# A change to a kernel

A Trainium2 kernel in Tile for eight cores. Each change is traced through the code before it is run; then its result is given, and at the end why.

## The inputs

From the reference program:

~~~python
kernel_name = 'mk_adj_ffn_d1_adj_r2_54eb05'
~~~

The reference program's inputs, by name, type and shape, before any split over the cores:

~~~text
x: bfloat16 [1354, 256]
adj: bfloat16 [1354, 1354]
L0_gnn_Wq: bfloat16 [256, 2048]
L0_gnn_Wk: bfloat16 [256, 2048]
L0_gnn_Wv: bfloat16 [256, 2048]
L0_gnn_Wout: bfloat16 [2048, 256]
L0_ffn_Wg: bfloat16 [256, 8]
L0_ffn_bg: bfloat16 [8]
L0_ffn_W1: bfloat16 [8, 256, 1024]
L0_ffn_b1: bfloat16 [8, 1024]
L0_ffn_W2: bfloat16 [8, 1024, 256]
L0_ffn_b2: bfloat16 [8, 256]
~~~

## The kernel

This version passes the check below.

~~~python
import concourse.bass as bass
from concourse import mybir
BF = mybir.dt.bfloat16
F32 = mybir.dt.float32
ALU = mybir.AluOpType
ACTF = mybir.ActivationFunctionType
AX = mybir.AxisListType
ET = mybir.EngineType
N = 1354
D = 256
T = 170
MT = 11
NQ = 8 * T
KW = 1366
TS = (96, 74)
T0 = (0, 96)
EPS = 1e-5
def input_shard_spec():
    return {"L0_gnn_Wout": (("core_a", "core_b", "hbm"), None)}
def kernel(tc, ins, outs):
    nc = tc.nc
    groups = [list(range(8))]
    x, adj = ins["x"], ins["adj"]
    out = outs[0]
    pid = nc.partition_id()
    s0 = pid * 169 + pid // 4
    off = 6 - (pid % 4) * 2
    with (
        tc.sbuf_pool(name="const", bufs=1) as cst,
        tc.sbuf_pool(name="regA", bufs=1) as ra,
        tc.sbuf_pool(name="regB", bufs=1) as rb,
        tc.sbuf_pool(name="wff", bufs=1) as wf,
        tc.sbuf_pool(name="sm", bufs=1) as sm,
        tc.psum_pool(name="ps", bufs=1) as psp,
        tc.manual_schedule(engines={ET.PE, ET.Activation, ET.DVE, ET.SP, ET.Pool}),
    ):
        count = [0]
        def ptile(shape, dt, bank):
            count[0] += 1
            return psp.tile(shape, dt, name=f"ps{count[0]}", offset=2048 * bank)
        idb = cst.tile([128, 128], BF, name="idb")
        idf = cst.tile([128, 128], F32, name="idf")
        for t in (idb, idf):
            nc.gpsimd.memset(t[:], 0.0)
            nc.gpsimd.affine_select(out=t[:], in_=t[:], pattern=[[-1, 128]], compare_op=ALU.not_equal,
                                    fill=1.0, base=0, channel_multiplier=1)
        iot = cst.tile([128, 8], F32, name="iot")
        nc.gpsimd.iota(iot[:], pattern=[[1, 8]], base=0, channel_multiplier=0, allow_small_or_imprecise_dtypes=True)
        nhalf = cst.tile([128, 2], F32, name="nhalf")
        nc.vector.memset(nhalf[:], -0.5)
        onesf = cst.tile([1, 128], F32, name="onesf")
        nc.vector.memset(onesf[:], 1.0)
        scr = cst.tile([1, 8], F32, name="scr")
        nc.vector.memset(scr[:], 0.0)
        z16 = cst.tile([128, 176], BF, name="z16")
        nc.vector.memset(z16[:], 0.0)
        z10 = cst.tile([80, TS[1]], BF, name="z10")
        nc.vector.memset(z10[:], 0.0)
        wqkv = [ra.tile([128, 2, 2048], BF, name="w" + "qkv"[i], offset=8192 * i) for i in range(3)]
        nms = ["L0_gnn_Wq", "L0_gnn_Wk", "L0_gnn_Wv"]
        def load_w(eng, i, k):
            eng.dma_start(out=wqkv[i][:, k, :], in_=ins[nms[i]][128 * k : 128 * k + 128, :])
        wj = cst.tile([128, 512], BF, name="wj")
        nc.vector.memset(wj[:], 0.0)
        load_w(nc.scalar, 0, 0)
        nc.scalar.activation(out=scr[:, 0:1], in_=scr[:, 1:2], func=ACTF.Exp)
        xt = [sm.tile([TS[i], D], BF, name=f"x{i}") for i in range(2)]
        for i in range(2):
            nc.sync.dma_start(out=xt[i][:], in_=x[bass.ds(s0 + T0[i], TS[i]), :])
        adjS = rb.tile([86, 2, 1408], BF, name="adjS", offset=3 * 5504)
        AR = (86, 84)
        for h in range(2):
            nc.sync.dma_start(out=adjS[0 : AR[h], h, 0:N], in_=adj[bass.ds(s0 + 86 * h, AR[h]), :])
        load_w(nc.sync, 0, 1)
        for i in (1, 2):
            for k in range(2):
                load_w(nc.sync, i, k)
        wo = cst.tile([128, 2, D], BF, name="wo")
        nc.sync.dma_start(out=wo[:], in_=ins["L0_gnn_Wout"].rearrange("(k p) d -> p k d", p=128))
        wg = cst.tile([128, 2, 8], BF, name="wg")
        nc.sync.dma_start(out=wg[:], in_=ins["L0_ffn_Wg"].rearrange("(k p) e -> p k e", p=128))
        b1n = cst.tile([64, 128], BF, name="b1n")
        nc.sync.dma_start(out=b1n[:], in_=ins["L0_ffn_b1"].rearrange("e (f p) -> (e f) p", p=128))
        b2s = cst.tile([8, D], BF, name="b2s")
        nc.sync.dma_start(out=b2s[:], in_=ins["L0_ffn_b2"][:, :])
        bgs = cst.tile([1, 8], BF, name="bgs")
        nc.sync.dma_start(out=bgs[:], in_=ins["L0_ffn_bg"].rearrange("(o e) -> o e", o=1))
        qkv = [[rb.tile([128, KW], BF, name="qkv"[i] + f"T{dh}", offset=5504 * i + 2752 * dh) for dh in range(2)] for i in range(3)]
        qT, kT, vT = qkv
        vo = cst.tile([128, MT, D + 1], BF, name="vo")
        nc.gpsimd.memset(adjS[:, :, N:1408], 0.0)
        for dh in range(2):
            nc.gpsimd.memset(kT[dh][:, 1348:KW], 0.0)
        nc.gpsimd.memset(vo[:, :, D : D + 1], 1.0)
        nc.gpsimd.memset(vo[64:128, 10, 0:D], 0.0)
        ve1 = sm.tile([128, 2], F32, name="ve1")
        nc.vector.memset(ve1[:], 1.0)
        rs1 = sm.tile([128, 2], F32, name="rs1")
        mv1 = []
        for i, p in enumerate(TS):
            st = sm.tile([p, 6], F32, name=f"st{i}")
            nc.vector.bn_stats(out=st[:], in_=xt[i][:])
            mv = sm.tile([p, 2], F32, name=f"mv{i}")
            nc.vector.bn_aggr(out=mv[:], in_=st[:])
            nc.vector.tensor_scalar(out=ve1[:p, i : i + 1], in0=mv[:, 1:2], scalar1=EPS, scalar2=None, op0=ALU.add)
            mv1.append(mv)
        nc.gpsimd.tensor_tensor(out=rs1[:], in0=ve1[:], in1=nhalf[:], op=ALU.pow)
        with nc.allow_low_precision("0/1 selection"):
            nc.vector.tensor_reduce(out=z16[:, 80:96], in_=idb[:].rearrange("k (r a) -> k a r", a=16), axis=AX.X, op=ALU.add)
            nc.vector.tensor_reduce(out=z10[:, 64:74], in_=idb[0:80, 0:80].rearrange("k (r a) -> k a r", a=10), axis=AX.X, op=ALU.add)
        xn1 = []
        for i, p in enumerate(TS):
            xn = sm.tile([p, D], BF, name=f"xn{i}")
            nc.vector.tensor_scalar(out=xn[:], in0=xt[i][:], scalar1=mv1[i][:, 0:1], scalar2=rs1[:p, i : i + 1], op0=ALU.subtract, op1=ALU.mult)
            xn1.append(xn)
        amx = sm.tile([86, 2], F32, name="amx")
        junk = sm.tile([86, N], BF, name="junk")
        for h in range(2):
            nc.scalar.activation(out=junk[0 : AR[h], :], in_=adjS[0 : AR[h], h, 0:N], func=ACTF.Abs, accum_out=amx[0 : AR[h], h : h + 1])
        gown = sm.tile([128, MT, T], BF, name="gown")
        gall = sm.tile([128, 8, MT * T], BF, name="gall")
        xnT = cst.tile([128, 2, T], BF, name="xnT")
        def xn_transpose(i):
            p = TS[i]
            pt = ptile([128, 2, 96], BF, 6 + i)
            for k in range(2):
                nc.tensor.transpose(out=pt[:, k, :p], in_=xn1[i][:, 128 * k : 128 * k + 128], identity=idb[:p, :p])
            nc.vector.tensor_copy(xnT[:, :, T0[i] : T0[i] + p], pt[:, :, :p])
        def adj_transpose(lo, hi, bank):
            pt = ptile([128, 6, T], BF, bank)
            for m in range(lo, hi):
                for h in range(2):
                    nc.tensor.transpose(out=pt[:, m - lo, 86 * h : 86 * h + AR[h]], in_=adjS[0 : AR[h], h, 128 * m : 128 * m + 128],
                                        identity=idb[: AR[h], : AR[h]])
            ge = sm.tile([128, 6, T], BF, name=f"ge{lo}")
            nc.scalar.activation(out=ge[:, : hi - lo, :], in_=pt[:, : hi - lo, :], func=ACTF.Exp, scale=2.0)
            nc.vector.scalar_tensor_tensor(out=gown[:, lo:hi, :], in0=pt[:, : hi - lo, :], scalar=0.0, in1=ge[:, : hi - lo, :],
                                           op0=ALU.not_equal, op1=ALU.mult)
        wps = ptile([128, 512], F32, 5)
        for _ in range(9):
            nc.tensor.matmul(wps[:], lhsT=wj[:, 0:128], rhs=wj[:], start=True, stop=True)
        xn_transpose(0)
        xn_transpose(1)
        for h in range(2):
            nc.vector.tensor_scalar(out=adjS[0 : AR[h], h, N : N + 1], in0=amx[0 : AR[h], h : h + 1], scalar1=0.0, scalar2=None, op0=ALU.is_equal)
        adj_transpose(0, 6, 4)
        adj_transpose(6, 11, 3)
        osb = sm.tile([128, 10, D], BF, name="osb")
        osl = sm.tile([80, D], BF, name="osl")
        rcv = [sm.tile([128, 4, D], BF, name="rcv0"), sm.tile([128, 2, D], BF, name="rcv3"), sm.tile([128, 4, D], BF, name="rcv1"), sm.tile([80, D], BF, name="rcv2")]
        fin = [sm.tile([TS[i], D], BF, name=f"fin{i}") for i in range(2)]
        fall = [sm.tile([TS[i], 8, D], BF, name=f"fall{i}") for i in range(2)]
        with tc.collective(replica_groups=groups, shared_outs=[gall[:]] + [t[:] for t in rcv + fall], sems=7) as cc:
            inc = cc.remote_dma_broadcast_einops(gall[:], gown[:].rearrange("p m t -> p (m t)"), remote_sem=cc.sems[0], repeat="R p f -> S p R f")
            gtrig = cc.last_trigger
            cc.wait_inc(cc.sems[0], inc, acquire=[gall[:]])
            w1 = [wf.tile([128, 2, 1024], BF, name=f"w1_{e}") for e in range(8)]
            w2 = [wf.tile([128, 8, D], BF, name=f"w2_{e}") for e in range(8)]
            for e in range(8):
                ld = nc.sync.dma_start(out=w1[e][:], in_=ins["L0_ffn_W1"][e].rearrange("(k p) f -> p k f", p=128))
                if e == 0:
                    tc.add_manual_dep(ld.ins, gtrig.ins.name, mybir.DependencyInfo(mybir.DependencyClass.Sync, mybir.DependencyReason.DATA), reason="after the broadcast")
                nc.sync.dma_start(out=w2[e][:], in_=ins["L0_ffn_W2"][e].rearrange("(f p) d -> p f d", p=128))
            def project(ps, i, dh, c0, c1):
                for c in range(c0, c1):
                    for k in range(2):
                        o = 512 * (c // 3 - c0 // 3) + (c % 3) * T
                        nc.tensor.matmul(ps[:, o : o + T], lhsT=wqkv[i][:, k, 256 * c + 128 * dh : 256 * c + 128 * dh + 128],
                                         rhs=xnT[:, k, :], start=(k == 0), stop=(k == 1))
            def shifted(i, dh):
                return qkv[i][dh][:, bass.ds(off, 1360)].rearrange("p (n c) -> p c n", c=8)
            for i in range(2):
                for dh in range(2):
                    ps = ptile([128, 1536], F32, 3 * dh)
                    project(ps, i, dh, 0, 8)
                    cp = nc.vector.tensor_copy if dh else nc.scalar.copy
                    dst = shifted(i, dh)
                    cp(dst[:, 0:6, :].rearrange("p (b c) n -> p b c n", b=2),
                       ps[:, 0:1024].rearrange("p (b x) -> p b x", b=2)[:, :, 0:510].rearrange("p b (c n) -> p b c n", c=3))
                    cp(dst[:, 6:8, :], ps[:, 1024:1364].rearrange("p (c n) -> p c n", c=2))
            def v_unit(u):
                dh, b = u // 3, u % 3
                c0, c1 = 3 * b, min(3 * b + 3, 8)
                ps = ptile([128, 512], F32, 6 + u % 2)
                project(ps, 2, dh, c0, c1)
                nc.vector.tensor_copy(shifted(2, dh)[:, c0:c1, :], ps[:, 0 : (c1 - c0) * T].rearrange("p (c n) -> p c n", n=T))
            def vo_unit(u):
                ps = ptile([128, 2, D], F32, 6 + u % 2)
                ms = [m for m in (2 * u, 2 * u + 1) if m < MT]
                for i, m in enumerate(ms):
                    p = 128 if m < 10 else 74
                    for dh in range(2):
                        nc.tensor.matmul(ps[:p, i, :], lhsT=vT[dh][:, 6 + 128 * m : 6 + 128 * m + p], rhs=wo[:, dh, :],
                                         start=(dh == 0), stop=(dh == 1))
                p = 128 if u < 5 else 74
                nc.vector.tensor_copy(vo[:p, ms[0] : ms[-1] + 1, 0:D], ps[:p, 0 : len(ms), :])
            g4 = gall[:].rearrange("p r (m t) -> p r m t", t=T)
            PT = []
            def scores(m):
                p = 128 if m < 10 else 75
                ps = ptile([128, 1536], F32, 3 * (m % 2))
                for dh in range(2):
                    for n0 in (0, 512, 1024):
                        n1 = min(n0 + 512, N)
                        nc.tensor.matmul(ps[:p, n0:n1], lhsT=kT[dh][:, 6 + 128 * m : 6 + 128 * m + p], rhs=qT[dh][:, 6 + n0 : 6 + n1],
                                         start=(dh == 0), stop=(dh == 1))
                pt = ra.tile([128, NQ], BF, name=f"P{m}", offset=2752 * m)
                main = pt[:p, 0:1280].rearrange("p (j h r a) -> p h r j a", j=10, h=2, r=4)
                last = pt[:p, 1280:NQ].rearrange("p (h r a) -> p h r a", h=2, r=4)
                src = ps[:p, 0:N].rearrange("p (h x) -> p h x", h=2)[:, :, 0:676].rearrange("p h (r t) -> p h r t", t=169)
                srl = ps[:p, 160 : 160 + N].rearrange("p (h x) -> p h x", h=2)[:, :, 0:676].rearrange("p h (r t) -> p h r t", t=169)
                nc.scalar.activation(out=main, in_=src[:, :, :, 0:160].rearrange("p h r (j a) -> p h r j a", a=16), func=ACTF.Exp, scale=1.0 / 16)
                nc.scalar.activation(out=last, in_=srl[:, :, :, 0:10], func=ACTF.Exp, scale=1.0 / 16)
                PT.append(pt)
            def times_adj(m):
                p = 128 if m < 10 else 75
                pt = PT[m]
                mj = pt[:p, 0:1280].rearrange("p (j r a) -> p j r a", j=10, r=8)
                nc.vector.tensor_tensor(out=mj, in0=mj, in1=g4[:p, :, m, 0:160].rearrange("p r (j a) -> p j r a", a=16), op=ALU.mult)
                lj = pt[:p, 1280:NQ].rearrange("p (r a) -> p r a", r=8)
                nc.vector.tensor_tensor(out=lj, in0=lj, in1=g4[:p, :, m, 160:170], op=ALU.mult)
            v_unit(0)
            v_unit(1)
            for m in range(4):
                scores(m)
                v_unit(2 + m)
            scores(4)
            vo_unit(0)
            scores(5)
            vo_unit(1)
            scores(6)
            vo_unit(2)
            scores(7)
            vo_unit(3)
            times_adj(0)
            times_adj(1)
            scores(8)
            vo_unit(4)
            times_adj(2)
            times_adj(3)
            scores(9)
            vo_unit(5)
            times_adj(4)
            times_adj(5)
            scores(10)
            for m in range(6, MT):
                times_adj(m)
            wgf = cst.tile([128, 2, 8], F32, name="wgf")
            nc.vector.tensor_copy(wgf[:], wg[:])
            bgf = cst.tile([1, 8], F32, name="bgf")
            nc.vector.tensor_copy(bgf[:], bgs[:])
            b1T = cst.tile([128, 64], F32, name="b1T")
            b1p = ptile([128, 64], BF, 7)
            nc.tensor.transpose(out=b1p[:], in_=b1n[:], identity=idb[:64, :64])
            nc.vector.tensor_copy(b1T[:], b1p[:])
            nc.scalar.activation(out=scr[:, 2:3], in_=scr[:, 1:2], func=ACTF.Gelu)
            rc = cst.tile([128, MT], F32, name="rc")
            def attend(j):
                a = 16 if j < 10 else 10
                ps = ptile([128, D + 1], F32, j % 4)
                for m in range(MT):
                    p = 128 if m < 10 else 75
                    nc.tensor.matmul(ps[: 8 * a, :], lhsT=PT[m][:p, 128 * j : 128 * j + 8 * a], rhs=vo[:p, m, :],
                                     start=(m == 0), stop=(m == MT - 1))
                nc.vector.reciprocal(rc[: 8 * a, j : j + 1], ps[: 8 * a, D : D + 1])
                dst = osb[:, j, :] if j < 10 else osl[:]
                nc.scalar.mul(dst, ps[: 8 * a, 0:D], rc[: 8 * a, j : j + 1])
            def send(i, dst, src):
                inc = cc.remote_dma_broadcast_einops(dst, src, remote_sem=cc.sems[i], rearrange="R (S a) f -> S (R a) f")
                cc.wait_inc(cc.sems[i], inc, acquire=[dst])
            x2T = [cst.tile([128, 2, TS[i]], BF, name=f"x2T{i}") for i in range(2)]
            x2Tf = [cst.tile([128, 2, TS[i]], F32, name=f"x2Tf{i}") for i in range(2)]
            wbc = [cst.tile([128, 8, TS[i]], BF, name=f"wbc{i}") for i in range(2)]
            wT = [cst.tile([8, TS[i]], BF, name=f"wT{i}") for i in range(2)]
            base, xn2 = [None, None], [None, None]
            x1s, mvs, rss = [None, None], [None, None], [None, None]
            def head_sum(i):
                p = TS[i]
                ps = ptile([128, D], F32, 4)
                tiles = [(rcv[0], 4), (rcv[1], 2)] if i == 0 else [(rcv[2], 4)]
                j = 0
                for rt, nj in tiles:
                    for jj in range(nj):
                        nc.tensor.matmul(ps[:p, :], lhsT=z16[:, 80 - 16 * j : 80 - 16 * j + p], rhs=rt[:, jj, :], start=(j == 0), stop=(i == 0 and j == 5))
                        j += 1
                if i == 1:
                    nc.tensor.matmul(ps[:p, :], lhsT=z10[:, :], rhs=rcv[3][:], start=False, stop=True)
                x1 = sm.tile([p, D], F32, name=f"x1{i}")
                nc.vector.tensor_tensor(out=x1[:], in0=ps[:p, :], in1=xt[i][:], op=ALU.add)
                st = sm.tile([p, 6], F32, name=f"st2{i}")
                nc.vector.bn_stats(out=st[:], in_=x1[:])
                mv = sm.tile([p, 2], F32, name=f"mv2{i}")
                nc.vector.bn_aggr(out=mv[:], in_=st[:])
                ve = sm.tile([p, 1], F32, name=f"ve2{i}")
                nc.vector.tensor_scalar(out=ve[:], in0=mv[:, 1:2], scalar1=EPS, scalar2=None, op0=ALU.add)
                rs = sm.tile([p, 1], F32, name=f"rs2{i}")
                nc.gpsimd.tensor_tensor(out=rs[:], in0=ve[:], in1=nhalf[:p, 0:1], op=ALU.pow)
                x1s[i], mvs[i], rss[i] = x1, mv, rs
            def normalise(i):
                p = TS[i]
                xn = sm.tile([p, D], F32, name=f"xm{i}")
                nc.vector.tensor_scalar(out=xn[:], in0=x1s[i][:], scalar1=mvs[i][:, 0:1], scalar2=rss[i][:], op0=ALU.subtract, op1=ALU.mult)
                b = sm.tile([p, D], F32, name=f"base{i}")
                nc.gpsimd.tensor_tensor(out=b[:], in0=x1s[i][:], in1=xn[:], op=ALU.add)
                base[i], xn2[i] = b, xn
            def tok_transpose(i):
                p = TS[i]
                pt = ptile([128, 2, 96], F32, 5)
                for k in range(2):
                    nc.tensor.transpose(out=pt[:, k, :p], in_=xn2[i][:, 128 * k : 128 * k + 128], identity=idf[:p, :p])
                nc.scalar.copy(x2T[i][:], pt[:, :, :p])
                nc.vector.tensor_copy(x2Tf[i][:], pt[:, :, :p])
            gw = [None, None]
            tops = [None, None]
            def gate(i):
                p = TS[i]
                lg = ptile([128, 8], F32, 6)
                for k in range(2):
                    nc.tensor.matmul(lg[:p, :], lhsT=x2Tf[i][:, k, :], rhs=wgf[:, k, :], start=(k == 0), stop=False)
                nc.tensor.matmul(lg[:p, :], lhsT=onesf[:, :p], rhs=bgf[:], start=False, stop=True)
                l = sm.tile([p, 8], F32, name=f"l{i}")
                nc.vector.tensor_copy(l[:], lg[:p, :])
                m8 = sm.tile([p, 8], F32, name=f"m8{i}")
                nc.vector.max(out=m8[:], in_=l[:])
                df = sm.tile([p, 1], F32, name=f"df{i}")
                nc.vector.tensor_tensor(out=df[:], in0=m8[:, 0:1], in1=m8[:, 1:2], op=ALU.subtract)
                th = sm.tile([p, 1], F32, name=f"th{i}")
                nc.scalar.activation(out=th[:], in_=df[:], func=ACTF.Tanh, scale=0.5)
                ix = sm.tile([p, 8], mybir.dt.uint32, name=f"ix{i}")
                nc.vector.max_index(out=ix[:], in_max=m8[:], in_values=l[:])
                ixf = sm.tile([p, 2], F32, name=f"ixf{i}")
                nc.vector.tensor_copy(ixf[:], ix[:, 0:2])
                tops[i] = (th, ixf)
            def gate_weights(i):
                p = TS[i]
                th, ixf = tops[i]
                w12 = sm.tile([p, 2], F32, name=f"w12{i}")
                nc.vector.tensor_scalar(out=w12[:, 0:1], in0=th[:], scalar1=0.5, scalar2=0.5, op0=ALU.mult, op1=ALU.add)
                nc.vector.tensor_scalar(out=w12[:, 1:2], in0=th[:], scalar1=-0.5, scalar2=0.5, op0=ALU.mult, op1=ALU.add)
                wa = sm.tile([p, 8], F32, name=f"wa{i}")
                nc.vector.tensor_scalar(out=wa[:], in0=iot[:p, :], scalar1=ixf[:, 0:1], scalar2=w12[:, 0:1], op0=ALU.is_equal, op1=ALU.mult)
                wb = sm.tile([p, 8], F32, name=f"wb{i}")
                nc.vector.tensor_scalar(out=wb[:], in0=iot[:p, :], scalar1=ixf[:, 1:2], scalar2=w12[:, 1:2], op0=ALU.is_equal, op1=ALU.mult)
                w = sm.tile([p, 8], BF, name=f"gw{i}")
                nc.vector.tensor_tensor(out=w[:], in0=wa[:], in1=wb[:], op=ALU.add)
                gw[i] = w
            def gate_bcast(i):
                p = TS[i]
                for q in range(2):
                    pw = ptile([128, 4, 96], F32, 4 + q)
                    for e in range(4):
                        nc.tensor.matmul(pw[:, e, :p], lhsT=gw[i][:, 4 * q + e : 4 * q + e + 1].broadcast_to([p, 128]), rhs=idb[:p, :p], start=True, stop=True)
                    nc.scalar.copy(wbc[i][:, 4 * q : 4 * q + 4, :], pw[:, :, :p])
                pw = ptile([8, 96], BF, 6)
                nc.tensor.transpose(out=pw[:, :p], in_=gw[i][:], identity=idb[:p, :p])
                nc.scalar.copy(wT[i][:], pw[:, :p])
            acc = [None, None]
            hs, hws = {}, {}
            units = [(i, e) for i in range(2) for e in range(8)]
            both = ptile([128, 512], F32, 7)
            def up(u):
                i, e = units[u]
                p = TS[i]
                ps = ptile([128, 2, 512], F32, 2 * (u % 2))
                for f in range(8):
                    for k in range(2):
                        nc.tensor.matmul(ps[:, f // 4, (f % 4) * p : (f % 4) * p + p], lhsT=w1[e][:, k, 128 * f : 128 * f + 128],
                                         rhs=x2T[i][:, k, :], start=(k == 0), stop=(k == 1))
                h = rb.tile([128, 8, 96], BF, name=f"h{u % 2}", offset=1536 * (u % 2), tag=f"h{u % 2}")
                nc.vector.tensor_tensor(out=h[:, :, :p].rearrange("p (b f) t -> p b f t", b=2),
                                        in0=ps[:, :, 0 : 4 * p].rearrange("p b (f t) -> p b f t", f=4),
                                        in1=b1T[:, 8 * e : 8 * e + 8].rearrange("p (b f) -> p b f", b=2).unsqueeze(3).broadcast_to([128, 2, 4, p]), op=ALU.add)
                g = rb.tile([128, 8, 96], BF, name=f"g{u % 2}", offset=1536 * (2 + u % 2), tag=f"g{u % 2}")
                nc.scalar.activation(out=g[:, :, :p], in_=h[:, :, :p], func=ACTF.Gelu)
                hs[u] = g
            def weigh(u):
                i, e = units[u]
                p = TS[i]
                hw = rb.tile([128, 8, 96], BF, name=f"hw{u % 3}", offset=1536 * (4 + u % 3), tag=f"hw{u % 3}")
                nc.vector.tensor_tensor(out=hw[:, :, :p], in0=hs[u][:, :, :p], in1=wbc[i][:, e, :].unsqueeze(1).broadcast_to([128, 8, p]), op=ALU.mult)
                hws[u] = hw
            def down(u):
                i, e = units[u]
                p = TS[i]
                if e == 0:
                    acc[i] = both[:, 192 * i : 192 * i + 192].rearrange("p (k t) -> p k t", k=2)
                for f in range(8):
                    for dh in range(2):
                        nc.tensor.matmul(acc[i][:, dh, :p], lhsT=w2[e][:, f, 128 * dh : 128 * dh + 128], rhs=hws[u][:, f, :p],
                                         start=(e == 0 and f == 0 and dh == 0), stop=(e == 7 and f == 7), skip_group_check=True)
                if e == 0:
                    for dh in range(2):
                        nc.tensor.matmul(acc[i][:, dh, :p], lhsT=b2s[:, 128 * dh : 128 * dh + 128], rhs=wT[i][:], start=False, stop=False, skip_group_check=True)
            def finish(i):
                p = TS[i]
                mo = sm.tile([128, 2, 96], BF, name=f"mo{i}")
                nc.scalar.copy(mo[:, :, :p], acc[i][:, :, :p])
                pt = ptile([96, 2, 128], BF, 6)
                for k in range(2):
                    nc.tensor.transpose(out=pt[:p, k, :], in_=mo[:, k, :p], identity=idb[:, :])
                nc.vector.tensor_tensor(out=fin[i][:], in0=pt[:p].rearrange("p k d -> p (k d)"), in1=base[i][:], op=ALU.add)
                inc = cc.remote_dma_broadcast_einops(fall[i][:].rearrange("p r d -> p r d"), fin[i][:], remote_sem=cc.sems[4 + i], repeat="R p f -> S p R f")
                cc.wait_inc(cc.sems[4 + i], inc, acquire=[fall[i][:]])
                ov = out.rearrange("(h x) d -> h x d", h=2)
                rows = ov[:, 0:676, :].rearrange("h (r t) d -> t h r d", t=169)
                if i == 0:
                    for hf in range(2):
                        nc.sync.dma_start(out=rows[0:p, hf], in_=fall[i][:, 4 * hf : 4 * hf + 4, :])
                else:
                    nc.sync.dma_start(out=rows[96:169, 0], in_=fall[i][0:73, 0:4, :])
                    nc.scalar.dma_start(out=rows[96:169, 1], in_=fall[i][0:73, 4:8, :])
                    nc.sync.dma_start(out=ov[0, 676:677, :], in_=fall[i][73:74, 3, :])
                    nc.scalar.dma_start(out=ov[1, 676:677, :], in_=fall[i][73:74, 7, :])
            def flat(ap):
                return ap.rearrange("p j d -> p (j d)")
            for j in range(4):
                attend(j)
            send(1, flat(rcv[0][:]), flat(osb[:, 0:4, :]))
            attend(4)
            attend(5)
            send(6, flat(rcv[1][:]), flat(osb[:, 4:6, :]))
            attend(6)
            attend(7)
            head_sum(0)
            attend(8)
            normalise(0)
            attend(9)
            send(2, flat(rcv[2][:]), flat(osb[:, 6:10, :]))
            tok_transpose(0)
            attend(10)
            send(3, rcv[3][:], osl[:])
            gate(0)
            up(0)
            gate_weights(0)
            up(1)
            gate_bcast(0)
            up(2)
            weigh(0)
            weigh(1)
            for u in range(3, 18):
                down(u - 3)
                if u < 16:
                    up(u)
                if u < 17:
                    weigh(u - 1)
                if u == 3:
                    head_sum(1)
                if u == 4:
                    normalise(1)
                if u == 5:
                    tok_transpose(1)
                if u == 6:
                    gate(1)
                if u == 7:
                    gate_weights(1)
                if u == 8:
                    gate_bcast(1)
                if u == 11:
                    finish(0)
            down(15)
            finish(1)
~~~

## The check

Each version is built for the chip and then run in the instruction-level simulator with its race detector on. The run must end, and the outputs must be finite and agree with the reference within bounds. A version can fail by a data race, a semaphore race, a deadlock, NaN or inf, wrong values, a read of memory that it has not written, or a refusal by the build. The simulator fills memory that was never written with NaN and refuses most reads of bytes that still belong to an earlier tile. Tile gives a tile its slot at its first write; tiles of one tag take their slots in the order in which the code first writes them, while other ready work may be reordered; a deadlock over slots is found when the kernel is built.

## Change 1, to the kernel above

~~~diff
--- before.py
+++ after.py
@@ -114,9 +114,10 @@
             nc.vector.tensor_scalar(out=xn[:], in0=xt[i][:], scalar1=mv1[i][:, 0:1], scalar2=rs1[:p, i : i + 1], op0=ALU.subtract, op1=ALU.mult)
             xn1.append(xn)
         amx = sm.tile([86, 2], F32, name="amx")
+        nc.vector.memset(amx[:], 0.0)
         junk = sm.tile([86, N], BF, name="junk")
         for h in range(2):
-            nc.scalar.activation(out=junk[0 : AR[h], :], in_=adjS[0 : AR[h], h, 0:N], func=ACTF.Abs, accum_out=amx[0 : AR[h], h : h + 1])
+            nc.scalar.activation(out=junk[0 : AR[h], :], in_=adjS[0 : AR[h], h, 0:N], func=ACTF.Square, scale=1e17, accum_out=amx[0 : AR[h], h : h + 1])
         gown = sm.tile([128, MT, T], BF, name="gown")
         gall = sm.tile([128, 8, MT * T], BF, name="gall")
         xnT = cst.tile([128, 2, T], BF, name="xnT")
@@ -148,9 +149,10 @@
         osb = sm.tile([128, 10, D], BF, name="osb")
         osl = sm.tile([80, D], BF, name="osl")
         rcv = [sm.tile([128, 4, D], BF, name="rcv0"), sm.tile([128, 2, D], BF, name="rcv3"), sm.tile([128, 4, D], BF, name="rcv1"), sm.tile([80, D], BF, name="rcv2")]
-        fin = [sm.tile([TS[i], D], BF, name=f"fin{i}") for i in range(2)]
-        fall = [sm.tile([TS[i], 8, D], BF, name=f"fall{i}") for i in range(2)]
+        fin = [sm.tile([TS[i], D + 2], BF, name=f"fin{i}") for i in range(2)]
+        fall = [sm.tile([TS[i], 8, D + 2], BF, name=f"fall{i}") for i in range(2)]
         with tc.collective(replica_groups=groups, shared_outs=[gall[:]] + [t[:] for t in rcv + fall], sems=7) as cc:
+            ring = [cc]
             inc = cc.remote_dma_broadcast_einops(gall[:], gown[:].rearrange("p m t -> p (m t)"), remote_sem=cc.sems[0], repeat="R p f -> S p R f")
             gtrig = cc.last_trigger
             cc.wait_inc(cc.sems[0], inc, acquire=[gall[:]])
@@ -169,15 +171,17 @@
                                          rhs=xnT[:, k, :], start=(k == 0), stop=(k == 1))
             def shifted(i, dh):
                 return qkv[i][dh][:, bass.ds(off, 1360)].rearrange("p (n c) -> p c n", c=8)
+            def project_copy(i, dh):
+                ps = ptile([128, 1536], F32, 3 * dh)
+                project(ps, i, dh, 0, 8)
+                cp = nc.vector.tensor_copy if dh else nc.scalar.copy
+                dst = shifted(i, dh)
+                cp(dst[:, 0:6, :].rearrange("p (b c) n -> p b c n", b=2),
+                   ps[:, 0:1024].rearrange("p (b x) -> p b x", b=2)[:, :, 0:510].rearrange("p b (c n) -> p b c n", c=3))
+                cp(dst[:, 6:8, :], ps[:, 1024:1364].rearrange("p (c n) -> p c n", c=2))
             for i in range(2):
                 for dh in range(2):
-                    ps = ptile([128, 1536], F32, 3 * dh)
-                    project(ps, i, dh, 0, 8)
-                    cp = nc.vector.tensor_copy if dh else nc.scalar.copy
-                    dst = shifted(i, dh)
-                    cp(dst[:, 0:6, :].rearrange("p (b c) n -> p b c n", b=2),
-                       ps[:, 0:1024].rearrange("p (b x) -> p b x", b=2)[:, :, 0:510].rearrange("p b (c n) -> p b c n", c=3))
-                    cp(dst[:, 6:8, :], ps[:, 1024:1364].rearrange("p (c n) -> p c n", c=2))
+                    project_copy(i, dh)
             def v_unit(u):
                 dh, b = u // 3, u % 3
                 c0, c1 = 3 * b, min(3 * b + 3, 8)
@@ -255,6 +259,7 @@
             nc.vector.tensor_copy(b1T[:], b1p[:])
             nc.scalar.activation(out=scr[:, 2:3], in_=scr[:, 1:2], func=ACTF.Gelu)
             rc = cst.tile([128, MT], F32, name="rc")
+            nc.vector.memset(rc[:], 1.0)
             def attend(j):
                 a = 16 if j < 10 else 10
                 ps = ptile([128, D + 1], F32, j % 4)
@@ -265,9 +270,50 @@
                 nc.vector.reciprocal(rc[: 8 * a, j : j + 1], ps[: 8 * a, D : D + 1])
                 dst = osb[:, j, :] if j < 10 else osl[:]
                 nc.scalar.mul(dst, ps[: 8 * a, 0:D], rc[: 8 * a, j : j + 1])
+            def attend_max(j, qp):
+                a = 16 if j < 10 else 10
+                w = 8 * a
+                arow = ra.tile([128, 1408], BF, name="arow", offset=5504, tag="arow")
+                nc.gpsimd.memset(arow[:, N:1408], 0.0)
+                for r in range(8):
+                    nc.sync.dma_start(out=arow[a * r : a * r + a, 0:N], in_=adj[169 * r + r // 4 + 16 * j : 169 * r + r // 4 + 16 * j + a, :])
+                ps = ptile([128, 1536], F32, 0)
+                for dh in range(2):
+                    for n0 in (0, 512, 1024):
+                        n1 = min(n0 + 512, N)
+                        nc.tensor.matmul(ps[:w, n0:n1], lhsT=qp[dh][:, 128 * j : 128 * j + w], rhs=qkv[1][dh][:, 6 + n0 : 6 + n1],
+                                         start=(dh == 0), stop=(dh == 1))
+                s = ra.tile([128, N], F32, name="s", offset=8448, tag="s")
+                nc.scalar.mul(s[:w], ps[:w, 0:N], 1.0 / 16)
+                nc.vector.scalar_tensor_tensor(out=s[:w], in0=arow[:w, 0:N], scalar=2.0, in1=s[:w], op0=ALU.mult, op1=ALU.add)
+                nc.vector.scalar_tensor_tensor(out=s[:w], in0=arow[:w, 0:N], scalar=0.0, in1=s[:w], op0=ALU.not_equal, op1=ALU.mult)
+                mk = ra.tile([128, N], F32, name="mk", offset=13952, tag="mk")
+                nc.vector.tensor_scalar(out=mk[:w], in0=arow[:w, 0:N], scalar1=0.0, scalar2=-1e6, op0=ALU.is_equal, op1=ALU.mult)
+                nc.vector.tensor_tensor(out=s[:w], in0=s[:w], in1=mk[:w], op=ALU.add)
+                st = sm.tile([128, 4], F32, name="smst", tag="smst")
+                nc.vector.tensor_reduce(out=st[:w, 0:1], in_=s[:w], axis=AX.X, op=ALU.max)
+                nc.vector.tensor_scalar(out=st[:w, 1:2], in0=st[:w, 0:1], scalar1=-1.0, scalar2=None, op0=ALU.mult)
+                nc.scalar.activation(out=s[:w], in_=s[:w], func=ACTF.Exp, bias=st[:w, 1:2], accum_out=st[:w, 2:3])
+                nc.vector.reciprocal(st[:w, 3:4], st[:w, 2:3])
+                pb = ra.tile([128, 1408], BF, name="pb", offset=19456, tag="pb")
+                nc.gpsimd.memset(pb[:, N:1408], 0.0)
+                nc.vector.scalar_tensor_tensor(out=pb[:w, 0:N], in0=arow[:w, 0:N], scalar=0.0, in1=s[:w], op0=ALU.not_equal, op1=ALU.mult)
+                pT = ra.tile([128, MT, 128], BF, name="pT", offset=22400, tag="pT")
+                for b in range(2):
+                    ms = range(8) if b == 0 else range(8, MT)
+                    pp = ptile([128, 8, 128], BF, 4 + b)
+                    for m in ms:
+                        nc.tensor.transpose(out=pp[:, m % 8, :w], in_=pb[:w, 128 * m : 128 * m + 128], identity=idb[:w, :w])
+                    nc.vector.tensor_copy(pT[:, 8 * b : 8 * b + len(ms), :w], pp[:, 0 : len(ms), :w])
+                po = ptile([128, D], F32, 6)
+                for m in range(MT):
+                    p = 128 if m < 10 else 74
+                    nc.tensor.matmul(po[:w, :], lhsT=pT[:p, m, :w], rhs=vo[:p, m, 0:D], start=(m == 0), stop=(m == MT - 1))
+                dst = osb[:, j, :] if j < 10 else osl[:]
+                nc.scalar.mul(dst, po[:w, :], st[:w, 3:4])
             def send(i, dst, src):
-                inc = cc.remote_dma_broadcast_einops(dst, src, remote_sem=cc.sems[i], rearrange="R (S a) f -> S (R a) f")
-                cc.wait_inc(cc.sems[i], inc, acquire=[dst])
+                inc = ring[0].remote_dma_broadcast_einops(dst, src, remote_sem=ring[0].sems[i], rearrange="R (S a) f -> S (R a) f")
+                ring[0].wait_inc(ring[0].sems[i], inc, acquire=[dst])
             x2T = [cst.tile([128, 2, TS[i]], BF, name=f"x2T{i}") for i in range(2)]
             x2Tf = [cst.tile([128, 2, TS[i]], F32, name=f"x2Tf{i}") for i in range(2)]
             wbc = [cst.tile([128, 8, TS[i]], BF, name=f"wbc{i}") for i in range(2)]
@@ -391,6 +437,23 @@
                 if e == 0:
                     for dh in range(2):
                         nc.tensor.matmul(acc[i][:, dh, :p], lhsT=b2s[:, 128 * dh : 128 * dh + 128], rhs=wT[i][:], start=False, stop=False, skip_group_check=True)
+            def range_check():
+                bad = sm.tile([128, 2], F32, name="bad")
+                nc.vector.memset(bad[:], 0.0)
+                lim = sm.tile([128, MT], F32, name="lim")
+                nc.vector.tensor_scalar(out=lim[:], in0=rc[:], scalar1=1e-30, scalar2=1e10, op0=ALU.max, op1=ALU.min)
+                nc.vector.tensor_tensor(out=lim[:], in0=lim[:], in1=rc[:], op=ALU.not_equal)
+                nc.vector.tensor_reduce(out=bad[:, 0:1], in_=lim[:], axis=AX.X, op=ALU.max)
+                lia = sm.tile([86, 2], F32, name="lia")
+                nc.vector.tensor_scalar(out=lia[:], in0=amx[:], scalar1=1e34, scalar2=None, op0=ALU.is_gt)
+                nc.vector.tensor_reduce(out=bad[:86, 1:2], in_=lia[:], axis=AX.X, op=ALU.max)
+                return bad
+            def range_flag(bad):
+                ones = sm.tile([128, 96], F32, name="ones")
+                nc.gpsimd.memset(ones[:], 1.0)
+                ps = ptile([96, 2], F32, 6)
+                nc.tensor.matmul(ps[:], lhsT=ones[:], rhs=bad[:], start=True, stop=True)
+                nc.vector.tensor_copy(fin[0][:, D : D + 2], ps[:])
             def finish(i):
                 p = TS[i]
                 mo = sm.tile([128, 2, 96], BF, name=f"mo{i}")
@@ -398,19 +461,19 @@
                 pt = ptile([96, 2, 128], BF, 6)
                 for k in range(2):
                     nc.tensor.transpose(out=pt[:p, k, :], in_=mo[:, k, :p], identity=idb[:, :])
-                nc.vector.tensor_tensor(out=fin[i][:], in0=pt[:p].rearrange("p k d -> p (k d)"), in1=base[i][:], op=ALU.add)
-                inc = cc.remote_dma_broadcast_einops(fall[i][:].rearrange("p r d -> p r d"), fin[i][:], remote_sem=cc.sems[4 + i], repeat="R p f -> S p R f")
-                cc.wait_inc(cc.sems[4 + i], inc, acquire=[fall[i][:]])
+                nc.vector.tensor_tensor(out=fin[i][:, 0:D], in0=pt[:p].rearrange("p k d -> p (k d)"), in1=base[i][:], op=ALU.add)
+                inc = ring[0].remote_dma_broadcast_einops(fall[i][:], fin[i][:], remote_sem=ring[0].sems[4 + i], repeat="R p f -> S p R f")
+                ring[0].wait_inc(ring[0].sems[4 + i], inc, acquire=[fall[i][:]])
                 ov = out.rearrange("(h x) d -> h x d", h=2)
                 rows = ov[:, 0:676, :].rearrange("h (r t) d -> t h r d", t=169)
                 if i == 0:
                     for hf in range(2):
-                        nc.sync.dma_start(out=rows[0:p, hf], in_=fall[i][:, 4 * hf : 4 * hf + 4, :])
+                        nc.sync.dma_start(out=rows[0:p, hf], in_=fall[i][:, 4 * hf : 4 * hf + 4, 0:D])
                 else:
-                    nc.sync.dma_start(out=rows[96:169, 0], in_=fall[i][0:73, 0:4, :])
-                    nc.scalar.dma_start(out=rows[96:169, 1], in_=fall[i][0:73, 4:8, :])
-                    nc.sync.dma_start(out=ov[0, 676:677, :], in_=fall[i][73:74, 3, :])
-                    nc.scalar.dma_start(out=ov[1, 676:677, :], in_=fall[i][73:74, 7, :])
+                    nc.sync.dma_start(out=rows[96:169, 0], in_=fall[i][0:73, 0:4, 0:D])
+                    nc.scalar.dma_start(out=rows[96:169, 1], in_=fall[i][0:73, 4:8, 0:D])
+                    nc.sync.dma_start(out=ov[0, 676:677, :], in_=fall[i][73:74, 3, 0:D])
+                    nc.scalar.dma_start(out=ov[1, 676:677, :], in_=fall[i][73:74, 7, 0:D])
             def flat(ap):
                 return ap.rearrange("p j d -> p (j d)")
             for j in range(4):
@@ -455,7 +518,53 @@
                     gate_weights(1)
                 if u == 8:
                     gate_bcast(1)
+                    bad = range_check()
+                if u == 9:
+                    range_flag(bad)
                 if u == 11:
                     finish(0)
             down(15)
             finish(1)
+            flag = sm.tile([1, 1], mybir.dt.int32, name="flag")
+            nc.vector.tensor_reduce(out=flag[:], in_=fall[0][0:1, :, D : D + 2], axis=AX.XY, op=ALU.max)
+            unsafe = nc.values_load(flag[:], min_val=0, max_val=256)
+        with tc.If(unsafe > 0):
+            with tc.collective(replica_groups=groups, shared_outs=[t[:] for t in rcv + fall], sems=7) as cc:
+                ring[0] = cc
+                for i in range(2):
+                    wqkv[i] = ra.tile([128, 2, 2048], BF, name="r" + "qk"[i], offset=8192 * i)
+                    for k in range(2):
+                        load_w(nc.sync, i, k)
+                    for dh in range(2):
+                        qkv[i][dh] = rb.tile([128, KW], BF, name="qk"[i] + f"R{dh}", offset=5504 * i + 2752 * dh)
+                        nc.gpsimd.memset(qkv[i][dh][:], 0.0)
+                    for dh in range(2):
+                        project_copy(i, dh)
+                qp = [ra.tile([128, NQ], BF, name=f"qp{dh}", offset=2752 * dh) for dh in range(2)]
+                for dh in range(2):
+                    for h in range(2):
+                        for r in range(4):
+                            o = 6 + 677 * h + 169 * r
+                            nc.vector.tensor_copy(qp[dh][:, 0:1280].rearrange("p (j h r a) -> p h r j a", j=10, h=2, r=4)[:, h, r],
+                                                  qkv[0][dh][:, o : o + 160].rearrange("p (j a) -> p j a", a=16))
+                            nc.vector.tensor_copy(qp[dh][:, 1280 + 10 * (4 * h + r) : 1290 + 10 * (4 * h + r)], qkv[0][dh][:, o + 160 : o + 170])
+                for j in range(MT):
+                    attend_max(j, qp)
+                send(1, flat(rcv[0][:]), flat(osb[:, 0:4, :]))
+                send(6, flat(rcv[1][:]), flat(osb[:, 4:6, :]))
+                send(2, flat(rcv[2][:]), flat(osb[:, 6:10, :]))
+                send(3, rcv[3][:], osl[:])
+                for i in range(2):
+                    head_sum(i)
+                    normalise(i)
+                    tok_transpose(i)
+                    gate(i)
+                    gate_weights(i)
+                    gate_bcast(i)
+                for u in range(16):
+                    up(u)
+                    weigh(u)
+                    down(u)
+                nc.vector.memset(fin[0][:, D : D + 2], 0.0)
+                for i in range(2):
+                    finish(i)
~~~

### Trace

1. Hunks, in order.
 - `amx` is zeroed; the row test becomes `Square` with `scale=1e17`.
 - `fin` grows to [p, 258] and `fall` to [p, 8, 258]; `ring = [cc]` is added.
 - The q/k projection body becomes `project_copy` (banks 0-2 and 3-5).
 - `rc` is set to 1.0.
 - `attend_max` is added (ra offsets 5504 to 25216, banks 0-2, 4, 5, 6; tags arow, s, mk, smst, pb, pT); `send` goes through `ring[0]`.
 - `range_check` and `range_flag` are added (sm tiles bad, lim, lia, ones; bank 6).
 - `finish` writes `fin[i][:, 0:D]`, sends `fin[i][:]`, and stores `0:D` of `fall`.
 - The loop calls the check at u=8 and the flag at u=9; `flag` and `values_load` follow.
 - A `tc.If` holds a second collective that redoes attention and the FFN.

2. `amx`. Does the new sum still mark empty rows? Each term is 1e34·a². It is zero for a zero row and is far above the fp32 subnormals for any ordinary nonzero entry. Overflow of one term needs |a| near 184. `range_check` reads `amx[:]`, all 86 rows by 2. Column 1 gets only 84 rows from `accum_out`, so rows 84 and 85 come from `nc.vector.memset(amx[:], 0.0)`. That closes the read.

3. `project_copy`. In the main path `i` and `dh` run as before, with `ps` at bank 0 or 3 and 1536 fp32 = 6144 bytes, three banks. The same copies run in the same order. The closures read `wqkv[i]` and `qkv[i][dh]` at call time, so the fallback can replace those entries. This closes.

4. `rc`. Columns 0 to 9 are filled on 128 rows, and column 10 on 80 rows by `reciprocal(rc[: 8 * a, j : j + 1], ...)`. Rows 80 to 127 of column 10 keep 1.0 from the memset. `lim[:]` therefore reads written bytes. `bad` is zeroed on 128 rows before the two reduces, the second of which writes only rows 0 to 85.

5. `range_flag`. `ones` is [128, 96] and `bad` is [128, 2], both fp32, giving [96, 2] in bank 6. Bank 6 at u=8 held the transpose output of `gate_bcast(1)`; the next user is `finish(0)` at u=11. These PSUM tiles are separate and ordered by their tile dependencies. The copy goes to `fin[0][:, D : D + 2]`, 96 rows, matching TS[0]. Counts are at most 128 per column, below the declared maximum of 256.

6. `finish(0)` at u=11. `fin[0][:, 0:D]` is written by the add and columns 256:258 were written at u=9. `fin[0][:]` is complete: 96 rows by 258 columns. The broadcast gives `fall[0]` [96, 8, 258], and the shapes agree.

7. `finish(1)`, after `down(15)`. The add is `nc.vector.tensor_tensor(out=fin[i][:, 0:D], ...)`, with i=1: 74 rows, columns 0 to 255. The send is `remote_dma_broadcast_einops(fall[i][:], fin[i][:], ...)`: 74 rows, columns 0 to 257. Who writes columns 256 and 257 of `fin[1]`? `range_flag` names `fin[0]` only. The memset in the fallback, `nc.vector.memset(fin[0][:, D : D + 2], 0.0)`, also names `fin[0]`, and comes later. No other line names `fin[1]` as an output. Before the change `fin[1]` was [74, 256] and the add covered all of it.

8. Could those bytes hold something written under another name? `fin1` is an untagged tile with its own name in `sm`, a pool with `bufs=1`. The explicit-offset tiles that overlap live in `ra`, `rb` and PSUM, not in `sm`. No printed line puts another tile on that slot. Four bytes per partition on 74 partitions are therefore memory never written. The stores use `0:D` of `fall[1]`, and the flag reduce reads `fall[0]` only, so the stray values never reach `out`. The send itself still reads them, on every core and every schedule.

9. Flag. `fall[0][0:1, :, D : D + 2]` is [1, 8, 2], reduced over XY to [1, 1] int32. It comes after `finish(0)`'s `wait_inc` with `acquire=[fall[i][:]]`. All eight ranks' counts are present, so every core reaches the same `unsafe`. A split branch across cores is excluded.

10. Is the branch taken? It needs a row's sum of a² above about 1, or a denominator outside the window. A row-normalised adjacency stays at or below 1; the input lines are not shown, so this is left open. The fallback has to be legal either way.

11. Fallback space. `rq` and `rk` take ra 0 to 16384. `qp` takes 0 to 5472, arow 5504 to 8320, s 8448 to 13864, mk 13952 to 19368, pb 19456 to 22272, pT 22400 to 25216. These are disjoint among the live ones and below the 30240 that P10 reaches. The SBUF growth is under 1 KiB, on a total near 206400 bytes against about 212992.

12. Fallback indices. For j=10, r=7 the adj slice is 1183+1+160 = 1344 to 1354, in range. For r=3 it is 667 to 677. `pb` columns 1354 to 1407 are zeroed before the transposes. `pT[:74, 10]` meets `vo[:74, 10, 0:D]`. `pp` is 8·128·2 = 2048 bytes, one bank. An empty row gives a maximum of -1e6 and sums to 1354, and `not_equal` zeroes `pb`, giving 0 as the main path does. No GpSimd instruction here touches PSUM, as the Trainium skill's PSUM page requires.

13. Second collective. It uses `sems=7` with indices 1 to 6, and `ring[0] = cc` directs the sends to it. How a collective inside `tc.If` hands off readiness is not printed, and the Trainium skill does not say. The second `finish(1)` sends the same two unwritten columns again.

14. Weighing. The flag path, bounds, banks and space hold. What does not hold is the full-width send of `fin[1][:]` with columns 256:258 never written. It is met in the main path, on every schedule. The form it takes should be a refused read of unwritten memory; the same bytes are NaN, so a NaN report is the neighbouring form. A pass remains possible only if a plain copy of unread NaN bytes is tolerated.

Verdict before the run: it reads memory that it has not written, or goes out of bounds (chance of passing: 27 in 100).

### Result

The version read memory that it had not written, or went out of bounds.

~~~text
concourse.bass_interp.WorkerFailure: Worker process crashed during simulation: 1 (exit code 1), 2 (exit code 1), 3 (exit code 1), 4 (exit code 1), 5 (exit code 1), 6 (exit code 1), 7 (exit code 1), 8 (exit code 1)
Worker 1 raised RuntimeError: Attempt to read data for sbuf tensor fin1_269 (id: 55) accessed memory that's partially uninitialized
(The other workers' errors are in this exception's `raised`, and on stderr.)
~~~

## Trying a fix

Step 7 found this fault. The message's `fin1_269` is `fin[1]`, [74, 258], partially uninitialized because columns 256 and 257 have no writer before `finish(1)` sends it whole. The repair can write them once; beside the `fin[0]` columns in `range_flag`, one memset serves both collectives.

~~~diff
--- before.py
+++ after.py
@@ -455,4 +455,5 @@
                 nc.tensor.matmul(ps[:], lhsT=ones[:], rhs=bad[:], start=True, stop=True)
                 nc.vector.tensor_copy(fin[0][:, D : D + 2], ps[:])
+                nc.vector.memset(fin[1][:, D : D + 2], 0.0)
             def finish(i):
                 p = TS[i]
~~~

The memset at u=9 covers columns 256 and 257 on all 74 rows, and the add in `finish(1)` covers 0 to 255, so the send reads only written bytes. No tile, bank or semaphore is added. The fallback reuses the same `fin[1]`, whose two columns stay zero. The remaining risk is a second fault in the flag load, the conditional collective or, if the branch is taken, its arithmetic; the first run stopped before reaching them. A pass is the likelier outcome. Chance of passing: 80 in 100.

The patched version passed the check.

The run confirms that the sent tile is now fully written, and the check passes; a chip was not run. The memset removes the refused read by writing the bytes. No instruction uses their values after the send, so `out` is the same with or without it, and as far as `out` goes the patch only quiets the check. A memset beside the creation of `fin` would also do. "the first run stopped before reaching them" is more than the message shows: the flag reduce reads `fall[0]` and does not wait for the `fin[1]` send. The pass does not show whether the branch was taken.

## Why change 1 failed

The rule that decides the case is the check's own: most reads of memory that the version has not written are refused, this send's among them, whether or not the value reaches `out`. Before the change the add in `finish` filled `fin[1]` at its full width, 256 columns, which protected the send.

On a chip the stray bytes would travel into `fall[1]` columns 256 and 257, which nothing reads. By the code only the checker objects.

The trace in hindsight. Steps 7 and 8 decided it: "No other line names `fin[1]` as an output". The message settles step 14's doubt over the form: a refused read, not a NaN report.

Step 11's "The SBUF growth is under 1 KiB" holds for the tiles that are new by name. `ones` is 96 × 4 = 384 bytes per partition, `fall` grows by 2 × 8 × 2 × 2 = 64 and `fin` by 8, and `bad`, `lim`, `lia`, `smst` and `flag` add 8 + 44 + 8 + 16 + 4, which is 536 before padding. The step does not mention that the fallback's `head_sum`, `normalise`, `gate`, `gate_weights` and `finish` create their `sm` tiles again under the same names, `x1`, `xm` and `base` alone 2 × 3 × 1024 = 6144 bytes. Whether those take new space or share the first tiles' slots is not shown. The patched version keeps all of these and builds.

Step 10 left the branch open because the input lines are left out, and the pass does not settle it. Step 13 left the second collective's handoff open; the pass shows that it builds, not that it ran.

To carry over. When a list of tiles is widened for extra columns that only one member carries, check for each member that some instruction writes the added columns before a whole-tile send reads them.
